# A change to a kernel

A Trainium2 kernel in raw Bass. Each change is traced through the code before it is run; then its result is given, and at the end why.

## The inputs

From the reference program:

~~~python
kernel_name = 'mk_seq_preln_d1_jaxref_r4_864439'
_drawn_inputs = setup_inputs
def setup_inputs(seed: int=0):
    np.random.seed(seed)
    _w = jnp.asarray
    def _L0_attn_setup():
        import jax, jax.numpy as jnp
        import numpy as np
        EPS = 1e-08
        def elu_feature_map(x):
            return jax.nn.elu(x) + 1.0
        key = jax.random.key(seed)
        ks = jax.random.split(key, 5)
        B, S, D = (2, 1024, 256)
        scale = 1.0 / np.sqrt(D).astype(np.float32)
        x = jax.random.normal(ks[0], (B, S, D), dtype=jnp.float32)
        Wq = jax.random.normal(ks[1], (D, D), dtype=jnp.float32) * scale
        Wk = jax.random.normal(ks[2], (D, D), dtype=jnp.float32) * scale
        Wv = jax.random.normal(ks[3], (D, D), dtype=jnp.float32) * scale
        Wo = jax.random.normal(ks[4], (D, D), dtype=jnp.float32) * scale
        return {'x': x, 'Wq': Wq, 'Wk': Wk, 'Wv': Wv, 'Wo': Wo}
    _L0_attn_in = _L0_attn_setup()
    def _L0_ffn_setup():
        import jax, jax.numpy as jnp
        import numpy as np
        E, H, I = (8, 256, 128)
        NG, TKG, TOPK = (4, 2, 4)
        SCALE = 2.5
        def _mlp(x, wg, wu, wd):
            return jax.nn.silu(x @ wg) * (x @ wu) @ wd
        key = jax.random.key(seed)
        ks = jax.random.split(key, 8)
        s = 0.02
        return {'hidden_states': jax.random.normal(ks[0], (32, 64, H), jnp.float32), 'gate_w': jax.random.normal(ks[1], (E, H), jnp.float32) * np.float32(np.sqrt(2.0 / H)), 'correction_bias': jnp.zeros((E,), jnp.float32), 'Wg': jax.random.normal(ks[2], (E, H, I), jnp.float32) * s, 'Wu': jax.random.normal(ks[3], (E, H, I), jnp.float32) * s, 'Wd': jax.random.normal(ks[4], (E, I, H), jnp.float32) * s, 'Wg_s': jax.random.normal(ks[5], (H, I), jnp.float32) * s, 'Wu_s': jax.random.normal(ks[6], (H, I), jnp.float32) * s, 'Wd_s': jax.random.normal(ks[7], (I, H), jnp.float32) * s}
    _L0_ffn_in = _L0_ffn_setup()
    _d = {'L0_attn_x': _L0_attn_in['x'], 'L0_attn_Wq': _L0_attn_in['Wq'], 'L0_attn_Wk': _L0_attn_in['Wk'], 'L0_attn_Wv': _L0_attn_in['Wv'], 'L0_attn_Wo': _L0_attn_in['Wo'], 'L0_ffn_gate_w': _L0_ffn_in['gate_w'], 'L0_ffn_correction_bias': _L0_ffn_in['correction_bias'], 'L0_ffn_Wg': _L0_ffn_in['Wg'], 'L0_ffn_Wu': _L0_ffn_in['Wu'], 'L0_ffn_Wd': _L0_ffn_in['Wd'], 'L0_ffn_Wg_s': _L0_ffn_in['Wg_s'], 'L0_ffn_Wu_s': _L0_ffn_in['Wu_s'], 'L0_ffn_Wd_s': _L0_ffn_in['Wd_s']}
    _x0 = _d['L0_attn_x']
    _d['L0_attn_x'] = jax.random.normal(jax.random.fold_in(jax.random.key(seed), 1), (16, 512, 256), dtype=_x0.dtype)
    del _x0
    return _d
def setup_inputs(seed=0):
    import zlib
    import numpy as np
    out = dict(_drawn_inputs(seed))
    spreads = {'L0_ffn_correction_bias': (0.0, 0.8)}
    factors = {'L0_attn_Wq': 4.311,
     'L0_ffn_gate_w': 4.889,
     'L0_ffn_Wg': 3.602,
     'L0_ffn_Wu': 3.56,
     'L0_ffn_Wd': 3.563,
     'L0_ffn_Wg_s': 4.876,
     'L0_ffn_Wu_s': 4.775,
     'L0_ffn_Wd_s': 4.799}
    for name, (base, spread) in spreads.items():
        noise = np.random.default_rng([zlib.crc32(name.encode()), seed]).standard_normal(out[name].shape)
        drawn = base * np.exp(spread * noise) if base else spread * noise
        out[name] = jnp.asarray(drawn.astype(out[name].dtype))
    for name, factor in factors.items():
        out[name] = (out[name] * factor).astype(out[name].dtype)
    return out
~~~

## The kernel

This version passes the check below. Parts that the changes do not touch are left out, as marked.

~~~python
import concourse.bass as bass
from concourse import mybir
from contextlib import ExitStack
import numpy as np
B, S, D = 16, 512, 256
H, DH = 16, 16
E, FF = 8, 128
GROUPS, TOP_GROUPS, TOP_K = 4, 2, 4
ROUTE_SCALE = 2.5
LN_EPS, ATT_EPS, ROUTE_EPS = 1e-5, 1e-8, 1e-20
P = 128
SUBS = S // P
RG = P // SUBS
KC = D // P
MH = P // DH
PAIRS = H // 2
PER_G = E // GROUPS
SLOTS = E + 1
HALF = SUBS // 2
ET, HR, CW, SM, XB = 3, 3, 4, 8, 3
BANKS = 6
WARM = 16
BEGIN, END = 3, B
STEP = {
# ... lines 25 to 56 left out
FIRST = {
# ... lines 58 to 65 left out
        up.3.0 k_turn.1.2
        """,
    "ACT": """
        piece.0.0 piece.1.0 turn.1.0 turn.0.0 piece.3.0 piece.2.0 k.0.0 q.0.0 k.1.0 piece.4.0 q_split.0.0
        v.1.0 q.1.0 mask.1.0 piece.5.0 v.0.0 mask.3.0 ln1_apply.0.1 k_turn.0.0 mask.5.0 mask.7.0 k_turn.1.0
        turn.0.1 turn.1.1 wide.0.0 q_split.1.0 piece.7.0 mask.9.0 mask.11.0 mask.15.0 mask.13.0 wide.1.0
        k.0.1 q.0.1 piece.6.0 q_split.0.1 at.0.0 piece.8.0 mask.1.1 at.1.0 mask.3.1 q.1.1 k.1.1 wide.0.1
        mask.5.1 k_turn.1.1 v.1.1 mask.7.1 k_turn.0.1 v.0.1 q_split.1.1 mask.11.1 turn.2.0 mask.9.1 turn.3.0
        piece.9.0 ln1_apply.0.2 mask.15.1 gate.0.0 mask.13.1 gate.1.0 turn.0.2 turn.1.2 route.0.0 gate.2.0
        k.0.2 q.0.2 wide.1.1 q_split.0.2 split.0.0 k_split.0.2 k.1.2 v.1.2 k_turn.0.2 at.0.1 at.1.1 v.0.2
        k_split.1.2 q.1.2 split.1.0 split.2.0 gate.3.0 gate.4.0 gate.5.0 k_turn.1.2 split.4.0 split.5.0
        split.3.0 wide.1.2 q_split.1.2
        """,
    "POOL": """
        rstd1.0.0 piece.1.0 piece.2.0 rstd1.0.1 piece.3.0 piece.4.0 mask.1.0 piece.5.0 qk.0.0 mask.3.0
        mask.7.0 mask.5.0 qk.1.0 piece.7.0 mask.11.0 mask.9.0 mask.15.0 mask.13.0 at.0.0 qk.0.1 at.1.0
        mask.3.1 mask.1.1 piece.8.0 mask.5.1 rstd2.0.0 mask.7.1 qk.1.1 rstd1.0.2 piece.9.0 mask.15.1
        mask.9.1 mask.13.1 mask.11.1 k_split.0.2 split.0.0 piece.6.0 weigh.1.0 qk.0.2 split.1.0 weigh.2.0
        qk.1.2 at.1.1 split.2.0 at.0.1 weigh.4.0 weigh.5.0 weigh.3.0 rstd2.0.1
        """,
    "DVE": """
# ... lines 87 to 95 left out
        ln2_apply.0.1 blocks.1.1 mask.7.2 mask.6.2 ln1_stats.0.3 gate.8.0 q_split.1.2 gate.7.0
        """,
    "SP": """
        load_x.0.0 consts.0.0 piece.0.0 piece.1.0 piece.3.0 piece.2.0 load_x.0.1 piece.5.0 piece.9.0
        piece.4.0 piece.6.0 load_x.0.2 piece.7.0 small.0.0 piece.8.0 cw_store.0.0 cw_load.0.0 cw_load.1.0
        cw_load.2.0 cw_load.4.0 load_x.0.3 cw_load.3.0
        """,
}
LAST = {
# ... lines 105 to 147 left out
BANK = {
# ... lines 149 to 158 left out
BANKED = ("turn", "v", "k", "q", "k_turn", "state", "scores", "o", "wo", "router", "gate", "up")
def entries(text):
    return [(name, int(i), int(n)) for name, i, n in (entry.split(".") for entry in text.split())]
def program(engine):
    step = entries(STEP[engine])
    middle = [(name, i, t - lag) for t in range(BEGIN, END) for name, i, lag in step if 0 <= t - lag < B]
    return entries(FIRST[engine]) + middle + entries(LAST[engine])
def slot_weights(i, b):
    return (i + 1) % SLOTS if b == B - 1 else i
def fills(name, i):
    if name == "scores":
        return [("scores", 4 * i + g) for g in range(4)]
    if name == "values":
        return [("o", i // 2)] if i % 2 == 0 else []
    return [(name, i)] if name in BANKED else []
def nth(engine, names, per=1):
    count, table = 0, {}
    for name, i, b in program(engine):
        if name in names:
            count += per
            table[name, i, b] = count
    return table
def nth_of(engine, name, i, per=1):
    batches = [b for other, j, b in program(engine) if (other, j) == (name, i)]
    return {b: per * (n + 1) for n, b in enumerate(batches)}
def fill_counts():
    count, table = 0, {}
    for name, i, b in program("PE"):
        if name == "scores":
            for g in range(4):
                count += 1
                table["scores", 4 * i + g, b] = count
        elif name in BANKED or name in ("values", "inter"):
            count += 1
            table[name, i, b] = count
    return table
def bank_uses():
    count, table = [0] * BANKS, {}
    for name, i, b in program("PE"):
        for use in fills(name, i):
            count[BANK[use]] += 1
            table[use + (b,)] = count[BANK[use]]
    return table
FILLED, USES = fill_counts(), bank_uses()
TURNED = [{b for name, j, b in program("PE") if (name, j) == part} for part in (("turn", 0), ("turn", 2), ("k_turn", 0))]
def linear_attention_moe(nc, x, w_qkvo, w_gate_up, w_down, w_router, bias, consts, out):
    f32, f32r = mybir.dt.float32, mybir.dt.float32r
    ALU, ACT, AX = mybir.AluOpType, mybir.ActivationFunctionType, mybir.AxisListType
    ctx = ExitStack()
    with ctx:
        def sb(name, shape, dt=f32):
            return ctx.enter_context(nc.sbuf_tensor(name, shape, dt))
        def ps(name, shape):
            return ctx.enter_context(nc.psum_tensor(name, shape, f32))
        def sem(name):
            return ctx.enter_context(nc.semaphore(name))
        wa_hi, wa_lo = (sb(f"wa_{n}", [P, KC, 4 * D], f32r) for n in ("hi", "lo"))
        wg_hi, wg_lo = (sb(f"wg_{n}", [P, SLOTS, 2, KC, FF], f32r) for n in ("hi", "lo"))
        wd_hi, wd_lo = (sb(f"wd_{n}", [P, SLOTS, D], f32r) for n in ("hi", "lo"))
        wr = sb("wr", [P, KC, RG])
        bias_sb = sb("bias_sb", [P, E])
        cst = sb("cst", [P, CONST_COLS])
# ... lines 221 to 228 left out
        x_mid = [sb(f"x_mid{i}", [P, SUBS, D]) for i in range(2)]
        xa_hi, xa_lo = (sb(f"xa_{n}", [P, KC, S], f32r) for n in ("hi", "lo"))
        at_hi, at_lo = (sb(f"at_{n}", [P, KC, S], f32r) for n in ("hi", "lo"))
        num_t = sb("num_t", [P, KC, S])
        norm2 = num_t[:, :, :].rearrange("p k (a d) -> p (k a) d", d=D)
        xt_hi, xt_lo = ([sb(f"xt_{n}{i}", [P, KC, S], f32r) for i in range(2)] for n in ("hi", "lo"))
# ... lines 235 to 238 left out
        k_hi, k_lo = (sb(f"k_{n}", [P, KC, S], f32r) for n in ("hi", "lo"))
        q_hi, q_lo = (sb(f"q_{n}", [P, 2, S], f32r) for n in ("hi", "lo"))
# ... lines 241 to 251 left out
        minus_mean, veps1, rstd1, shift1 = (sb(n, [P, SUBS]) for n in ("minus_mean", "veps1", "rstd1", "shift1"))
        veps2, rstd2 = (sb(n, [P, SUBS]) for n in ("veps2", "rstd2"))
        compare = sb("compare", [P, S // DH, DH + 1])
        def compared(n):
            return compare[:, 0:SUBS * n, 0:2 * n].rearrange("p (s a) (t b) -> p s a t b", s=SUBS, t=2)
# ... lines 257 to 266 left out
        cw_all = sb("cw_all", [P, CW, S])
        et = sb("et", [P, ET, S])
        h_hi, h_lo = (sb(f"h_{n}", [P, HR, S], f32r) for n in ("hi", "lo"))
        bank = [ps(f"bank{i}", [P, S]) for i in range(BANKS)]
        y_bank = [ps(f"y_bank{i}", [P, 2, D]) for i in range(2)]
        cw_dram = nc.dram_tensor("cw_dram", [2, E, S], f32, kind="Internal").ap()
        x_dram = [nc.dram_tensor(f"x{i}_dram", [2, SUBS * D, P], f32, kind="Internal").ap() for i in (1, 2)]
        k_dram = nc.dram_tensor("k_dram", [2, KC * (SUBS - 1) * P, P], f32, kind="Internal").ap()
        x_v = x.rearrange("b (s p) d -> b p s d", p=P)
        out_v = out.rearrange("b (s p) d -> b p s d", p=P)
        cst_in, small_in, zeros_set = sem("cst_in"), sem("small_in"), sem("zeros_set")
        split_hi, SPLIT_HI = sem("split_hi"), nth("ACT", ("piece",))
        attn_split, SPLIT_DVE = sem("attn_split"), nth("DVE", ("piece",))
        split_lo, SPLIT_POOL = sem("split_lo"), nth("POOL", ("piece",))
        x_half = sem("x_half")
        x_loaded = [sem(f"x_loaded{i}") for i in range(XB)]
        out_sent = [sem(f"out_sent{i}") for i in range(2)]
        cw_stored = sem("cw_stored")
        cw_loaded = [sem(f"cw_loaded{i}") for i in range(CW)]
        cw_last = [sem(f"cw_last{i}") for i in range(E - CW)]
        filled = sem("filled")
        drained = [sem(f"drained{i}") for i in range(BANKS)]
        down_done, half_done = sem("down_done"), sem("half_done")
        DOWN = nth("PE", ("down",))
        shift_ready, SHIFT = sem("shift_ready"), nth("POOL", ("rstd1",))
        rstd1_ready = sem("rstd1_ready")
# ... lines 293 to 301 left out
        EXPO = nth("ACT", ("k", "q"))
# ... lines 303 to 306 left out
        UNSPLIT = min(b for _, _, b in K_HI)
# ... lines 308 to 322 left out
        y_drained, Y_DRAINED = sem("y_drained"), nth("DVE", ("result",), 2)
# ... lines 324 to 329 left out
        GOT = [nth_of("SP", "get", i, 16) for i in range(3)]
# ... lines 331 to 333 left out
        def wait_for(eng, s, value):
            if value > shown.get((id(eng), id(s)), 0):
                eng.wait_ge(s, value)
                shown[id(eng), id(s)] = value
        def wait(eng, s, table, name, i, b):
            if b >= 0:
                wait_for(eng, s, table[name, i, b])
        def wait_filled(eng, name, i, b):
            wait(eng, filled, FILLED, name, i, b)
        def wait_drained(eng, name, i, b):
            if b >= 0:
                wait_for(eng, drained[BANK[name, i]], USES[name, i, b])
        def wait_free(eng, use, b):
            n = USES[use + (b,)] - 1
            if n > 0:
                wait_for(eng, drained[BANK[use]], n)
        def wait_blocks(eng, i, b):
            n = BLOCKED["blocks", i, b] - 1
            if n > 0:
                wait_for(eng, put_done, 64 * n)
            else:
                for j in range(4):
                    wait_filled(eng, "scores", j, UNSPLIT - 1)
        def wait_weighed(eng, i, b):
            if ("weigh", i, b) in WEIGHED:
                wait_for(eng, weighed, WEIGHED["weigh", i, b])
            else:
                wait_for(eng, weighed_dve, WEIGHED_DVE["weigh", i, b])
        def wait_h_lo(eng, i, b):
            if ("split", i, b) in H_LO:
                wait_for(eng, h_lo_done, H_LO["split", i, b])
            else:
                wait_for(eng, h_lo_dve, H_LO_DVE["split", i, b])
        def cw_extra(k):
            return scores[:, k - CW, :, :].rearrange("p a q -> p (a q)")
        def cw_buffer(eng, i, b):
            k = slot_weights(i, b) - 1
            if b == B - 1 and k >= CW:
                wait_for(eng, cw_last[k - CW], 16)
                return cw_extra(k)
            n = E * b + k
            wait_for(eng, cw_loaded[n % CW], 16 * (n // CW + 1))
            return cw_all[:, n % CW, :]
        def wait_at(eng, i, b):
            if b < 0:
                return
            if ("at", i, b) in AT_LO:
                wait_for(eng, at_lo_done, AT_LO["at", i, b])
            else:
                wait_for(eng, at_lo_pool, AT_POOL["at", i, b])
        def wait_normal(eng, which, b):
            for i in (2 * which, 2 * which + 1):
                if b in TURNED[which]:
                    wait_drained(eng, "turn", i, b)
                else:
                    wait_for(eng, taken_lo, TAKEN_LO["take", i, b])
        def slot(b, e, n):
            return divmod(SLOTS * b + e - n, SLOTS)
        GU = 2 * KC * FF
        staging = ([cw_all[:, 2 * j:2 * j + 2, :].rearrange("p a n -> p (a n)") for j in range(2)]
                   + [scores[:, 2 * j:2 * j + 2, :, :].rearrange("p a h n -> p (a h n)") for j in range(4)]
                   + [x_mid[1 - j][:, :, :].rearrange("p s d -> p (s d)") for j in range(2)])
        PIECES = [(w_qkvo[:, kc], 4 * D, wa_hi[:, kc], wa_lo[:, kc]) for kc in range(KC)]
        for s in range(0, SLOTS, 2):
            n = min(2, SLOTS - s)
            PIECES.append((w_gate_up[:, s * GU:(s + n) * GU], n * GU,
# ... lines 400 to 403 left out
            PIECES.append((w_down[:, s * D:(s + n) * D], n * D,
                           wd_hi[:, s:s + n].rearrange("p s n -> p (s n)"),
                           wd_lo[:, s:s + n].rearrange("p s n -> p (s n)")))
        NP, NS = len(PIECES), len(staging)
        staged = [sem(f"staged{n}") for n in range(NP)]
        GATE_PIECE = [KC + i // 2 for i in range(SLOTS)]
        DOWN_PIECE = [KC + (SLOTS + 1) // 2 + i // 4 for i in range(SLOTS)]
        def wait_split(eng, n):
            if ("piece", n, 0) in SPLIT_DVE:
                wait_for(eng, attn_split, SPLIT_DVE["piece", n, 0])
            else:
                wait_for(eng, split_lo, SPLIT_POOL["piece", n, 0])
        block = ctx.enter_context(nc.Block())
        @block.sync
        def _(sp):
            def load_x(b):
                wait_drained(sp, "wo", 0, b - XB)
                wait_drained(sp, "wo", 1, b - XB)
                if b == 0:
                    sp.dma_start(x_in[0][:, 0:HALF, :], x_v[0][:, 0:HALF, :]).then_inc(x_half, 16)
                    sp.dma_start(x_in[0][:, HALF:SUBS, :], x_v[0][:, HALF:SUBS, :]).then_inc(x_loaded[0], 16)
                else:
                    sp.dma_start(x_in[b % XB][:, :, :], x_v[b]).then_inc(x_loaded[b % XB], 16)
            for name, i, b in program("SP"):
                if name == "load_x":
                    load_x(b)
                elif name == "consts":
                    sp.dma_start(cst[:, :], consts).then_inc(cst_in, 16)
                elif name == "small":
                    sp.dma_start(bias_sb[:, :], bias.partition_broadcast(P)).then_inc(small_in, 16)
                    sp.dma_start(wr[:, :, :], w_router).then_inc(small_in, 16)
                elif name == "piece":
                    if i >= NS:
                        wait_split(sp, i - NS)
                    src, cols, _, _ = PIECES[i]
                    sp.dma_start(staging[i % NS][:, 0:cols], src).then_inc(staged[i], 16)
                elif name == "cw_store":
                    sp.wait_ge(cw_turned, b + 1)
                    for g in range(SUBS):
                        sp.dma_start(cw_dram[b % 2][:, g * P:(g + 1) * P], cw_t[RG * g:RG * g + E, :])\
                            .then_inc(cw_stored, 16)
                elif name == "cw_load":
                    sp.wait_ge(cw_stored, 64 * b + 64)
                    if b == 0:
                        for n in range(NS, NP):
                            wait_split(sp, n)
                    if b == B - 1 and i >= CW:
                        for j in range(SUBS):
# ... lines 452 to 467 left out
                elif name == "get":
                    sp.wait_ge(put_done, PUT["put", i, b])
                    if i == 2:
                        wait_filled(sp, "state", 0, b - 1)
                        wait_filled(sp, "state", 1, b - 1)
                        sp.dma_start(k_tok[:, :, :, :].rearrange("p m c d -> p (m c) d"),
                                     k_dram[b % 2].rearrange("(n p) d -> p n d", p=P)).then_inc(got[2], 16)
                    else:
                        sp.dma_start(landed[i].rearrange("p s k n -> p (s k) n"),
                                     x_dram[i][b % 2].rearrange("(n p) d -> p n d", p=P)).then_inc(got[i], 16)
                elif name == "store":
                    for j in range(2):
                        half = slice(j * HALF, (j + 1) * HALF)
                        sp.wait_ge(y_drained, Y_DRAINED["result", 0, b] - 1 + j)
                        sp.dma_start(out_v[b][:, half, :], x_mid[b % 2][:, half, :]).then_inc(out_sent[b % 2], 16)
            sp.wait_ge(out_sent[0], 32 * (B // 2))
            sp.wait_ge(out_sent[1], 32 * (B // 2))
        @block.scalar
        def _(act):
            def weights_high(n):
                _, cols, hi, _ = PIECES[n]
                act.wait_ge(staged[n], 16)
                nc.scalar.activation(hi, staging[n % NS][:, 0:cols], ACT.Copy).then_inc(split_hi, 1)
            act.wait_ge(zeros_set, 1)
            nc.scalar.activation(warm[:, :], power, ACT.Tanh)
            for name, i, b in program("ACT"):
                if name == "piece":
                    weights_high(i)
                elif name == "ln1_apply":
                    act.wait_ge(shift_ready, SHIFT["rstd1", 0, b])
                    wait_drained(act, "k", 1, b - 1)
                    wait_drained(act, "q", 1, b - 1)
# ... lines 500 to 560 left out
                elif name == "k_split":
                    act.wait_ge(drained[BANK["k", i]], USES["k", i, b])
                    wait_filled(act, "scores", 8 * i + 3, b - 1)
                    wait_filled(act, "scores", 8 * i + 7, b - 1)
                    nc.scalar.activation(k_hi[:, i, :], kf[:, i, :], ACT.Copy).then_inc(k_hi_done, 1)
                elif name == "k_turn":
                    act.wait_ge(filled, FILLED["k_turn", i, b])
                    wait_filled(act, "state", i, b - 1)
                    nc.scalar.activation(k_tok[:, i, :, :].rearrange("p c d -> p (c d)"),
                                         bank[BANK["k_turn", i]][:, 0:(SUBS - 1) * P], ACT.Copy)\
                        .then_inc(drained[BANK["k_turn", i]], 1)
                elif name == "mask":
                    if b == 0:
                        wait_split(act, KC + (i % SM) // 2)
                    act.wait_ge(filled, FILLED["scores", i, b])
                    wait_filled(act, "values", (i // 4 - 2) % 4, b if i >= 8 else b - 1)
                    nc.scalar.activation(scores[:, i % SM, :, :].rearrange("p h q -> p (h q)"),
# ... lines 578 to 610 left out
        def _(pool):
            nc.gpsimd.memset(power, -0.5).then_inc(zeros_set, 1)
            nc.gpsimd.memset(v_win[:, :, :, 1, :], 0.0).then_inc(zeros_set, 1)
            nc.gpsimd.memset(cw[:, :, :], 0.0).then_inc(zeros_set, 1)
            pool.wait_ge(zeros_set, 1)
            for name, i, b in program("POOL"):
                if name == "piece":
                    pool.wait_ge(split_hi, SPLIT_HI["piece", i, 0])
                    _, cols, hi, lo = PIECES[i]
                    nc.gpsimd.tensor_tensor(lo, staging[i % NS][:, 0:cols], hi.bitcast(f32), ALU.subtract)\
                        .then_inc(split_lo, 1)
                elif name == "rstd1":
                    pool.wait_ge(var1_ready, VAR1["ln1_stats", 0, b])
                    wait(pool, norm1_ready, NORM1, "ln1_apply", 0, b - 1)
                    nc.gpsimd.tensor_tensor(rstd1[:, :], veps1[:, :], power, ALU.pow).then_inc(rstd1_ready, 1)
                    pool.wait_ge(rstd1_ready, b + 1)
                    nc.gpsimd.tensor_tensor(shift1[:, :], minus_mean[:, :], rstd1[:, :], ALU.mult)\
                        .then_inc(shift_ready, 1)
                elif name == "take":
                    pool.wait_ge(taken_hi, TAKEN_HI["take", i, b])
                    dst, hi = (xa_lo, xa_hi) if i < 2 else (xt_lo[b % 2], xt_hi[b % 2])
                    nc.gpsimd.tensor_tensor(dst[:, i % 2, :].rearrange("p (s n) -> p s n", n=P),
                                            landed[i // 2][:, :, i % 2, :],
                                            hi[:, i % 2, :].bitcast(f32).rearrange("p (s n) -> p s n", n=P),
                                            ALU.subtract).then_inc(taken_lo, 1)
                elif name == "k_split":
                    pool.wait_ge(k_hi_done, K_HI["k_split", i, b])
                    nc.gpsimd.tensor_tensor(k_lo[:, i, :], kf[:, i, :], k_hi[:, i, :].bitcast(f32), ALU.subtract)\
                        .then_inc(k_lo_done, 1)
                elif name == "rstd2":
                    pool.wait_ge(var2_ready, VAR2["ln2_stats", 0, b])
                    wait(pool, norm2_ready, NORM2, "ln2_apply", 0, b - 1)
                    nc.gpsimd.tensor_tensor(rstd2[:, :], veps2[:, :], power, ALU.pow).then_inc(rstd2_ready, 1)
                elif name == "qk":
                    pool.wait_ge(cum_done, CUM["cum", i, b])
                    pool.wait_ge(drained[BANK["q", i]], USES["q", i, b])
                    nc.gpsimd.tensor_tensor(cum[:, i, :], cum[:, i, :], qf[:, i, :], ALU.mult).then_inc(qk_done, 1)
                elif name == "mask":
                    pool.wait_ge(drained[BANK["scores", i]], USES["scores", i, b])
                    nc.gpsimd.tensor_tensor(scores[:, i % SM, :, :], scores[:, i % SM, :, :],
                                            causal.unsqueeze(1).broadcast_to([P, 4, P]), ALU.mult).then_inc(masked, 1)
                elif name == "at":
                    pool.wait_ge(at_hi_done, AT_HI["at", i, b])
                    nc.gpsimd.tensor_tensor(at_lo[:, i, :], num_t[:, i, :], at_hi[:, i, :].bitcast(f32), ALU.subtract)\
                        .then_inc(at_lo_pool, 1)
                elif name == "weigh":
                    weights = cw_buffer(pool, i, b)
                    pool.wait_ge(drained[BANK["up", i]], USES["up", i, b])
                    nc.gpsimd.tensor_tensor(et[:, i % ET, :], et[:, i % ET, :], weights, ALU.mult).then_inc(weighed, 1)
                elif name == "split":
                    pool.wait_ge(h_hi_done, H_HI["split", i, b])
                    nc.gpsimd.tensor_tensor(h_lo[:, i % HR, :], et[:, i % ET, :], h_hi[:, i % HR, :].bitcast(f32),
                                            ALU.subtract).then_inc(h_lo_done, 1)
        @block.vector
        def _(dve):
            pair = sig_c[:, :, :].rearrange("p s (g t) -> p s g t", t=PER_G)
            own = [0]
            def link(ins):
                own[0] += 1
                ins.then_inc(chain, 1)
                dve.wait_ge(chain, own[0])
            def layernorm_stats(src, mv, veps, ready, loaded=None, value=0):
                for s in range(SUBS):
                    if loaded is not None and s == HALF:
                        dve.wait_ge(loaded, value)
                    last = nc.vector.bn_stats(stats[:, s, :], src[:, s, :])
                link(last)
                for j in range(SUBS):
                    last = nc.vector.bn_aggr(mv[:, j, :], stats[:, j, :])
                link(last)
                nc.vector.tensor_scalar(veps[:, :], mv[:, :, 1], LN_EPS, None, ALU.add).then_inc(ready, 1)
            def beaten(values, n, cmp, before, rank):
                other = values.unsqueeze(2).broadcast_to([P, SUBS, n, n])
                own_v = values.unsqueeze(3).broadcast_to([P, SUBS, n, n])
                nc.vector.tensor_tensor(cmp[:, :, :, 0, :], other, own_v, ALU.is_gt)
                link(nc.vector.tensor_tensor(cmp[:, :, :, 1, :], other, own_v, ALU.is_equal))
                link(nc.vector.tensor_tensor(cmp[:, :, :, 1, :], cmp[:, :, :, 1, :],
                                             before.unsqueeze(1).broadcast_to([P, SUBS, n, n]), ALU.mult))
                link(nc.vector.tensor_reduce(rank[:, :, :], cmp[:, :, :, :, :].rearrange("p s a t b -> p (s a) (t b)"),
                                             AX.X, ALU.add))
            link(nc.vector.memset(compare[:, :, DH:DH + 1], ATT_EPS))
            for name, i, b in program("DVE"):
# ... lines 693 to 707 left out
                elif name == "ln1_apply":
                    dve.wait_ge(shift_ready, SHIFT["rstd1", 0, b])
                    for s in range(SUBS):
                        last = nc.vector.tensor_scalar(norm1[:, s, :], x_in[b % XB][:, s, :], rstd1[:, s:s + 1],
                                                       shift1[:, s:s + 1], ALU.mult, ALU.add)
                    last.then_inc(norm1_ready, 1)
                    dve.wait_ge(cst_in, 16)
                elif name == "turn":
                    dve.wait_ge(turn_hi, TURN_HI["turn", i, b])
                    dst, hi = (xa_lo, xa_hi) if i < 2 else (xt_lo[b % 2], xt_hi[b % 2])
                    nc.vector.tensor_tensor(dst[:, i % 2, :], bank[BANK["turn", i]][:, :],
                                            hi[:, i % 2, :].bitcast(f32), ALU.subtract)\
                        .then_inc(drained[BANK["turn", i]], 1)
                elif name in ("k", "q"):
                    dve.wait_ge(exp_done, EXPO[name, i, b])
# ... lines 723 to 761 left out
                        last = nc.vector.transpose(blocks[:, j * n:(j + 1) * n], src[:, j, 0:n])
                    last.then_inc(blocked, 1)
                elif name == "state":
                    dve.wait_ge(filled, FILLED["state", i, b])
                    wait_filled(dve, "inter", 2 * i, b - 1)
                    wait_filled(dve, "inter", 2 * i + 1, b - 1)
                    nc.vector.tensor_tensor(st[:, i, :, :].rearrange("p c (g n) -> p c g n", g=4),
# ... lines 769 to 778 left out
                    nc.vector.tensor_tensor(st[:, i, 2, :], st[:, i, 1, :], st[:, i, 2, :], ALU.add)\
                        .then_inc(state_done, 1)
                elif name == "cum":
                    dve.wait_ge(drained[BANK["k", i]], USES["k", i, b])
                    wait(dve, rden_spread, SPREAD, "spread", i, b - 1)
                    nc.vector.tensor_tensor_scan(cum[:, i, :], one.broadcast_to([P, S]), kf[:, i, :], 0.0,
                                                 ALU.mult, ALU.add).then_inc(cum_done, 1)
                elif name == "mask":
                    if b == 0:
                        wait_split(dve, KC + (i % SM) // 2)
                    dve.wait_ge(filled, FILLED["scores", i, b])
                    wait_filled(dve, "values", (i // 4 - 2) % 4, b if i >= 8 else b - 1)
                    nc.vector.tensor_tensor(scores[:, i % SM, :, :],
# ... lines 792 to 794 left out
                elif name == "den":
                    dve.wait_ge(qk_done, QK["qk", i, b])
                    wait(dve, rden_wide, WIDE, "wide", i, b - 1)
                    link(nc.vector.transpose(block_t, cum[:, i, :].rearrange("p (a d) -> p a d", d=DH)))
                    link(nc.vector.tensor_reduce(den[:, :], compare[:, :, :], AX.X, ALU.add))
# ... lines 800 to 900 left out
                elif name == "split":
                    dve.wait_ge(h_hi_done, H_HI["split", i, b])
                    nc.vector.tensor_tensor(h_lo[:, i % HR, :], et[:, i % ET, :], h_hi[:, i % HR, :].bitcast(f32),
                                            ALU.subtract).then_inc(h_lo_dve, 1)
                elif name == "result":
                    for j in range(2):
                        if j == 0:
                            dve.wait_ge(half_done, b + 1)
                        else:
                            dve.wait_ge(down_done, DOWN["down", SLOTS - 1, b])
                        xm = x_mid[b % 2][:, 2 * j:2 * j + 2, :]
                        nc.vector.tensor_tensor(xm, xm, y_bank[j][:, :, :], ALU.add).then_inc(y_drained, 1)
        @block.tensor
        def _(pe):
            def product(dst, lhs, rhs, first, last, shared=False):
                (lh, ll), (rh, rl) = lhs, rhs
                for n, (l, r) in enumerate(((lh, rh), (lh, rl), (ll, rh))):
                    ins = nc.tensor.matmul(dst, l, r, start=first and n == 0, stop=last and n == 2,
                                           skip_group_check=shared)
                return ins
            def cols(parts, *index):
                return tuple(p[index] for p in parts)
            WA, WG, WD = (wa_hi, wa_lo), (wg_hi, wg_lo), (wd_hi, wd_lo)
            XA, AT = (xa_hi, xa_lo), (at_hi, at_lo)
            ALL = slice(None)
            pe.wait_ge(cst_in, 16)
            for n in range(WARM):
                nc.tensor.transpose(bank[BANK["turn", 0]][:, 0:P], ident, ident)
            for name, i, b in program("PE"):
                XT = (xt_hi[b % 2], xt_lo[b % 2])
# ... lines 931 to 942 left out
                elif name == "down":
                    wait_h_lo(pe, i, b)
                    if i == 0:
                        wait(pe, y_drained, Y_DRAINED, "result", 0, b - 1)
                    if b == 0:
                        wait_split(pe, DOWN_PIECE[i])
                    for s in range(SUBS):
                        last = product(y_bank[s // 2][:, s % 2, :],
                                       (h_hi[:, i % HR, s * P:(s + 1) * P], h_lo[:, i % HR, s * P:(s + 1) * P]),
                                       cols(WD, ALL, slot_weights(i, b), ALL), i == 0 and s % 2 == 0, i == SLOTS - 1, shared=True)
                        if i == SLOTS - 1 and s == HALF - 1:
                            last.then_inc(half_done, 1)
                    last.then_inc(down_done, 1)
                elif name == "warm":
                    for _ in range(i):
                        nc.tensor.transpose(y_bank[0][:, 0, 0:P], ident, ident)
                elif name == "turn":
                    norm = norm1 if i < 2 else norm2
                    if i < 2:
                        pe.wait_ge(norm1_ready, NORM1["ln1_apply", 0, b])
                    else:
                        pe.wait_ge(norm2_ready, NORM2["ln2_apply", 0, b])
# ... lines 965 to 968 left out
                elif name in ("v", "wo"):
# ... lines 970 to 972 left out
                        wait_at(pe, 0, b)
                        wait_at(pe, 1, b)
                    if b == 0:
                        for n in range(KC):
                            wait_split(pe, n)
                    src = XA if name == "v" else AT
                    w0 = 2 * D if name == "v" else 3 * D
# ... lines 980 to 1081 left out
C_IDENT = 0
C_CAUSAL = C_IDENT + P
C_BLOCK = C_CAUSAL + P
C_EO = C_BLOCK + P
C_TIE_E = C_EO + 2
C_TIE_G = C_TIE_E + E * E
C_ONE = C_TIE_G + GROUPS * GROUPS
CONST_COLS = C_ONE + 1
def constants():
    c = np.zeros((P, CONST_COLS), np.float32)
    p = np.arange(P)
    c[:, C_IDENT:C_IDENT + P] = np.eye(P)
    c[:, C_CAUSAL:C_CAUSAL + P] = p[None, :] >= p[:, None]
    c[:, C_BLOCK:C_BLOCK + P] = (p[:, None] // DH) == (p[None, :] // DH)
    c[:, C_EO] = (p // DH) % 2 == 0
    c[:, C_EO + 1] = (p // DH) % 2 == 1
    for at, n in ((C_TIE_E, E), (C_TIE_G, GROUPS)):
        c[:, at:at + n * n] = (np.arange(n)[None, :] < np.arange(n)[:, None]).reshape(-1)
    c[:, C_ONE] = 1.0
    return c
def kernel(**inputs):
# ... lines 1103 to 1106 left out
    gate = np.concatenate([g["ffn_Wg_s"][None], g["ffn_Wg"]])
    up = np.concatenate([g["ffn_Wu_s"][None], g["ffn_Wu"]])
    down = np.concatenate([g["ffn_Wd_s"][None], g["ffn_Wd"]])
# ... lines 1110 to 1121 left out
    for name, v in arrays.items():
        v = np.ascontiguousarray(v)
        ins[f"in_{name}"] = v
        args.append(nc.dram_tensor(f"in_{name}", v.shape, mybir.dt.from_np(v.dtype), kind="ExternalInput").ap())
    args.append(nc.dram_tensor("out_y", (B, S, D), mybir.dt.float32, kind="ExternalOutput").ap())
# ... lines 1127 to 1130 left out
~~~

## The check

Each version is built for the chip and then run in the instruction-level simulator with its race detector on. The run must end, and the outputs must be finite and agree with the reference within bounds. A version can fail by a data race, a semaphore race, a deadlock, NaN or inf, wrong values, a read of memory that it has not written, or a refusal by the build. The simulator fills memory that was never written with NaN and refuses most reads of bytes that still belong to an earlier tile. The race detector takes semaphore waits and drains, with what follows from them, as order. Queue order serves between TensorE's matmuls and transposes, except in the row-tile case below; on another engine it does not order a compute instruction's write after an earlier compute instruction's read, whatever the distance. It also counts as data races, when nothing orders them, two engines on one PSUM bank and 32-partition quadrant, reads included; two matmuls from different row tiles of one tiling mode into one bank and quadrant; and two Pool instructions in which different Q7 cores both read or both write the same 16 partitions, the cores being counted from each operand's start partition. A wait on an engine's compute instruction covers its earlier compute instructions. Most reads of SBUF or PSUM bytes last written under another tensor's name are refused, padding included.

## Change 1, to the kernel above

~~~diff
--- before.py
+++ after.py
@@ -66,21 +66,21 @@
         up.3.0 k_turn.1.2
         """,
     "ACT": """
-        piece.0.0 piece.1.0 turn.1.0 turn.0.0 piece.3.0 piece.2.0 k.0.0 q.0.0 k.1.0 piece.4.0 q_split.0.0
-        v.1.0 q.1.0 mask.1.0 piece.5.0 v.0.0 mask.3.0 ln1_apply.0.1 k_turn.0.0 mask.5.0 mask.7.0 k_turn.1.0
-        turn.0.1 turn.1.1 wide.0.0 q_split.1.0 piece.7.0 mask.9.0 mask.11.0 mask.15.0 mask.13.0 wide.1.0
-        k.0.1 q.0.1 piece.6.0 q_split.0.1 at.0.0 piece.8.0 mask.1.1 at.1.0 mask.3.1 q.1.1 k.1.1 wide.0.1
+        piece.0.0 piece.1.0 piece.2.0 piece.3.0 turn.1.0 turn.0.0 piece.5.0 piece.4.0 k.0.0 q.0.0 k.1.0 piece.6.0 q_split.0.0
+        v.1.0 q.1.0 mask.1.0 piece.7.0 v.0.0 mask.3.0 ln1_apply.0.1 k_turn.0.0 mask.5.0 mask.7.0 k_turn.1.0
+        turn.0.1 turn.1.1 wide.0.0 q_split.1.0 piece.9.0 mask.9.0 mask.11.0 mask.15.0 mask.13.0 wide.1.0
+        k.0.1 q.0.1 piece.8.0 q_split.0.1 at.0.0 piece.10.0 mask.1.1 at.1.0 mask.3.1 q.1.1 k.1.1 wide.0.1
         mask.5.1 k_turn.1.1 v.1.1 mask.7.1 k_turn.0.1 v.0.1 q_split.1.1 mask.11.1 turn.2.0 mask.9.1 turn.3.0
-        piece.9.0 ln1_apply.0.2 mask.15.1 gate.0.0 mask.13.1 gate.1.0 turn.0.2 turn.1.2 route.0.0 gate.2.0
+        piece.11.0 ln1_apply.0.2 mask.15.1 gate.0.0 mask.13.1 gate.1.0 turn.0.2 turn.1.2 route.0.0 gate.2.0
         k.0.2 q.0.2 wide.1.1 q_split.0.2 split.0.0 k_split.0.2 k.1.2 v.1.2 k_turn.0.2 at.0.1 at.1.1 v.0.2
         k_split.1.2 q.1.2 split.1.0 split.2.0 gate.3.0 gate.4.0 gate.5.0 k_turn.1.2 split.4.0 split.5.0
         split.3.0 wide.1.2 q_split.1.2
         """,
     "POOL": """
-        rstd1.0.0 piece.1.0 piece.2.0 rstd1.0.1 piece.3.0 piece.4.0 mask.1.0 piece.5.0 qk.0.0 mask.3.0
-        mask.7.0 mask.5.0 qk.1.0 piece.7.0 mask.11.0 mask.9.0 mask.15.0 mask.13.0 at.0.0 qk.0.1 at.1.0
-        mask.3.1 mask.1.1 piece.8.0 mask.5.1 rstd2.0.0 mask.7.1 qk.1.1 rstd1.0.2 piece.9.0 mask.15.1
-        mask.9.1 mask.13.1 mask.11.1 k_split.0.2 split.0.0 piece.6.0 weigh.1.0 qk.0.2 split.1.0 weigh.2.0
+        rstd1.0.0 piece.1.0 piece.2.0 piece.3.0 piece.4.0 rstd1.0.1 piece.5.0 piece.6.0 mask.1.0 piece.7.0 qk.0.0 mask.3.0
+        mask.7.0 mask.5.0 qk.1.0 piece.9.0 mask.11.0 mask.9.0 mask.15.0 mask.13.0 at.0.0 qk.0.1 at.1.0
+        mask.3.1 mask.1.1 piece.10.0 mask.5.1 rstd2.0.0 mask.7.1 qk.1.1 rstd1.0.2 piece.11.0 mask.15.1
+        mask.9.1 mask.13.1 mask.11.1 k_split.0.2 split.0.0 piece.8.0 weigh.1.0 qk.0.2 split.1.0 weigh.2.0
         qk.1.2 at.1.1 split.2.0 at.0.1 weigh.4.0 weigh.5.0 weigh.3.0 rstd2.0.1
         """,
     "DVE": """
@@ -96,8 +96,8 @@
         ln2_apply.0.1 blocks.1.1 mask.7.2 mask.6.2 ln1_stats.0.3 gate.8.0 q_split.1.2 gate.7.0
         """,
     "SP": """
-        load_x.0.0 consts.0.0 piece.0.0 piece.1.0 piece.3.0 piece.2.0 load_x.0.1 piece.5.0 piece.9.0
-        piece.4.0 piece.6.0 load_x.0.2 piece.7.0 small.0.0 piece.8.0 cw_store.0.0 cw_load.0.0 cw_load.1.0
+        load_x.0.0 consts.0.0 piece.0.0 piece.1.0 piece.2.0 piece.3.0 consts.1.0 piece.5.0 piece.4.0 load_x.0.1 piece.7.0 piece.11.0
+        piece.6.0 piece.8.0 load_x.0.2 piece.9.0 small.0.0 piece.10.0 cw_store.0.0 cw_load.0.0 cw_load.1.0
         cw_load.2.0 cw_load.4.0 load_x.0.3 cw_load.3.0
         """,
 }
@@ -274,7 +274,7 @@
         k_dram = nc.dram_tensor("k_dram", [2, KC * (SUBS - 1) * P, P], f32, kind="Internal").ap()
         x_v = x.rearrange("b (s p) d -> b p s d", p=P)
         out_v = out.rearrange("b (s p) d -> b p s d", p=P)
-        cst_in, small_in, zeros_set = sem("cst_in"), sem("small_in"), sem("zeros_set")
+        ident_in, cst_in, small_in, zeros_set = sem("ident_in"), sem("cst_in"), sem("small_in"), sem("zeros_set")
         split_hi, SPLIT_HI = sem("split_hi"), nth("ACT", ("piece",))
         attn_split, SPLIT_DVE = sem("attn_split"), nth("DVE", ("piece",))
         split_lo, SPLIT_POOL = sem("split_lo"), nth("POOL", ("piece",))
@@ -390,10 +390,13 @@
         def slot(b, e, n):
             return divmod(SLOTS * b + e - n, SLOTS)
         GU = 2 * KC * FF
-        staging = ([cw_all[:, 2 * j:2 * j + 2, :].rearrange("p a n -> p (a n)") for j in range(2)]
+        NA = 2 * KC
+        staging = ([cw_all[:, j, :] for j in range(NA)]
                    + [scores[:, 2 * j:2 * j + 2, :, :].rearrange("p a h n -> p (a h n)") for j in range(4)]
-                   + [x_mid[1 - j][:, :, :].rearrange("p s d -> p (s d)") for j in range(2)])
-        PIECES = [(w_qkvo[:, kc], 4 * D, wa_hi[:, kc], wa_lo[:, kc]) for kc in range(KC)]
+                   + [x_mid[1 - j][:, :, :].rearrange("p s d -> p (s d)") for j in range(2)]
+                   + [cw_all[:, 0:2, :].rearrange("p a n -> p (a n)"), cw_all[:, 2, :]])
+        PIECES = [(w_qkvo[:, kc, cs], 2 * D, wa_hi[:, kc, cs], wa_lo[:, kc, cs])
+                  for cs in (slice(0, 2 * D), slice(2 * D, 4 * D)) for kc in range(KC)]
         for s in range(0, SLOTS, 2):
             n = min(2, SLOTS - s)
             PIECES.append((w_gate_up[:, s * GU:(s + n) * GU], n * GU,
@@ -404,10 +407,10 @@
             PIECES.append((w_down[:, s * D:(s + n) * D], n * D,
                            wd_hi[:, s:s + n].rearrange("p s n -> p (s n)"),
                            wd_lo[:, s:s + n].rearrange("p s n -> p (s n)")))
-        NP, NS = len(PIECES), len(staging)
+        NP, NS = len(PIECES), len(staging) - 2
         staged = [sem(f"staged{n}") for n in range(NP)]
-        GATE_PIECE = [KC + i // 2 for i in range(SLOTS)]
-        DOWN_PIECE = [KC + (SLOTS + 1) // 2 + i // 4 for i in range(SLOTS)]
+        GATE_PIECE = [NA + i // 2 for i in range(SLOTS)]
+        DOWN_PIECE = [NA + (SLOTS + 1) // 2 + i // 4 for i in range(SLOTS)]
         def wait_split(eng, n):
             if ("piece", n, 0) in SPLIT_DVE:
                 wait_for(eng, attn_split, SPLIT_DVE["piece", n, 0])
@@ -428,15 +431,21 @@
                 if name == "load_x":
                     load_x(b)
                 elif name == "consts":
-                    sp.dma_start(cst[:, :], consts).then_inc(cst_in, 16)
+                    if i == 0:
+                        sp.dma_start(cst[:, 0:C_CAUSAL], consts[:, 0:C_CAUSAL]).then_inc(ident_in, 16)
+                    else:
+                        sp.dma_start(cst[:, C_CAUSAL:], consts[:, C_CAUSAL:]).then_inc(cst_in, 16)
                 elif name == "small":
                     sp.dma_start(bias_sb[:, :], bias.partition_broadcast(P)).then_inc(small_in, 16)
                     sp.dma_start(wr[:, :, :], w_router).then_inc(small_in, 16)
                 elif name == "piece":
-                    if i >= NS:
-                        wait_split(sp, i - NS)
+                    if i == NS:
+                        wait_split(sp, 0)
+                        wait_split(sp, 1)
+                    elif i > NS:
+                        wait_split(sp, 2)
                     src, cols, _, _ = PIECES[i]
-                    sp.dma_start(staging[i % NS][:, 0:cols], src).then_inc(staged[i], 16)
+                    sp.dma_start(staging[i][:, 0:cols], src).then_inc(staged[i], 16)
                 elif name == "cw_store":
                     sp.wait_ge(cw_turned, b + 1)
                     for g in range(SUBS):
@@ -475,19 +484,23 @@
                     else:
                         sp.dma_start(landed[i].rearrange("p s k n -> p (s k) n"),
                                      x_dram[i][b % 2].rearrange("(n p) d -> p n d", p=P)).then_inc(got[i], 16)
+                elif name == "store" and b == B - 1:
+                    for j in range(SUBS):
+                        sp.wait_ge(y_drained, Y_DRAINED["result", 0, b] - 1 + j)
+                        sp.dma_start(out_v[b][:, j, :], x_mid[b % 2][:, j, :]).then_inc(out_sent[b % 2], 16)
                 elif name == "store":
                     for j in range(2):
                         half = slice(j * HALF, (j + 1) * HALF)
                         sp.wait_ge(y_drained, Y_DRAINED["result", 0, b] - 1 + j)
                         sp.dma_start(out_v[b][:, half, :], x_mid[b % 2][:, half, :]).then_inc(out_sent[b % 2], 16)
             sp.wait_ge(out_sent[0], 32 * (B // 2))
-            sp.wait_ge(out_sent[1], 32 * (B // 2))
+            sp.wait_ge(out_sent[1], 32 * (B // 2) + 32)
         @block.scalar
         def _(act):
             def weights_high(n):
                 _, cols, hi, _ = PIECES[n]
                 act.wait_ge(staged[n], 16)
-                nc.scalar.activation(hi, staging[n % NS][:, 0:cols], ACT.Copy).then_inc(split_hi, 1)
+                nc.scalar.activation(hi, staging[n][:, 0:cols], ACT.Copy).then_inc(split_hi, 1)
             act.wait_ge(zeros_set, 1)
             nc.scalar.activation(warm[:, :], power, ACT.Tanh)
             for name, i, b in program("ACT"):
@@ -571,7 +584,7 @@
                         .then_inc(drained[BANK["k_turn", i]], 1)
                 elif name == "mask":
                     if b == 0:
-                        wait_split(act, KC + (i % SM) // 2)
+                        wait_split(act, NA + (i % SM) // 2)
                     act.wait_ge(filled, FILLED["scores", i, b])
                     wait_filled(act, "values", (i // 4 - 2) % 4, b if i >= 8 else b - 1)
                     nc.scalar.activation(scores[:, i % SM, :, :].rearrange("p h q -> p (h q)"),
@@ -617,7 +630,7 @@
                 if name == "piece":
                     pool.wait_ge(split_hi, SPLIT_HI["piece", i, 0])
                     _, cols, hi, lo = PIECES[i]
-                    nc.gpsimd.tensor_tensor(lo, staging[i % NS][:, 0:cols], hi.bitcast(f32), ALU.subtract)\
+                    nc.gpsimd.tensor_tensor(lo, staging[i][:, 0:cols], hi.bitcast(f32), ALU.subtract)\
                         .then_inc(split_lo, 1)
                 elif name == "rstd1":
                     pool.wait_ge(var1_ready, VAR1["ln1_stats", 0, b])
@@ -679,6 +692,14 @@
                     last = nc.vector.bn_aggr(mv[:, j, :], stats[:, j, :])
                 link(last)
                 nc.vector.tensor_scalar(veps[:, :], mv[:, :, 1], LN_EPS, None, ALU.add).then_inc(ready, 1)
+            def last_result(b):
+                for s in range(SUBS):
+                    if s == 0:
+                        dve.wait_ge(half_done, b + 1)
+                    elif s == HALF:
+                        dve.wait_ge(down_done, DOWN["down", SLOTS - 1, b])
+                    xm = x_mid[b % 2][:, s, :]
+                    nc.vector.tensor_tensor(xm, xm, y_bank[s // 2][:, s % 2, :], ALU.add).then_inc(y_drained, 1)
             def beaten(values, n, cmp, before, rank):
                 other = values.unsqueeze(2).broadcast_to([P, SUBS, n, n])
                 own_v = values.unsqueeze(3).broadcast_to([P, SUBS, n, n])
@@ -711,7 +732,6 @@
                         last = nc.vector.tensor_scalar(norm1[:, s, :], x_in[b % XB][:, s, :], rstd1[:, s:s + 1],
                                                        shift1[:, s:s + 1], ALU.mult, ALU.add)
                     last.then_inc(norm1_ready, 1)
-                    dve.wait_ge(cst_in, 16)
                 elif name == "turn":
                     dve.wait_ge(turn_hi, TURN_HI["turn", i, b])
                     dst, hi = (xa_lo, xa_hi) if i < 2 else (xt_lo[b % 2], xt_hi[b % 2])
@@ -762,6 +782,7 @@
                         last = nc.vector.transpose(blocks[:, j * n:(j + 1) * n], src[:, j, 0:n])
                     last.then_inc(blocked, 1)
                 elif name == "state":
+                    wait_for(dve, cst_in, 16)
                     dve.wait_ge(filled, FILLED["state", i, b])
                     wait_filled(dve, "inter", 2 * i, b - 1)
                     wait_filled(dve, "inter", 2 * i + 1, b - 1)
@@ -779,13 +800,15 @@
                     nc.vector.tensor_tensor(st[:, i, 2, :], st[:, i, 1, :], st[:, i, 2, :], ALU.add)\
                         .then_inc(state_done, 1)
                 elif name == "cum":
+                    wait_for(dve, cst_in, 16)
                     dve.wait_ge(drained[BANK["k", i]], USES["k", i, b])
                     wait(dve, rden_spread, SPREAD, "spread", i, b - 1)
                     nc.vector.tensor_tensor_scan(cum[:, i, :], one.broadcast_to([P, S]), kf[:, i, :], 0.0,
                                                  ALU.mult, ALU.add).then_inc(cum_done, 1)
                 elif name == "mask":
-                    if b == 0:
-                        wait_split(dve, KC + (i % SM) // 2)
+                    wait_for(dve, cst_in, 16)
+                    if b == 0:
+                        wait_split(dve, NA + (i % SM) // 2)
                     dve.wait_ge(filled, FILLED["scores", i, b])
                     wait_filled(dve, "values", (i // 4 - 2) % 4, b if i >= 8 else b - 1)
                     nc.vector.tensor_tensor(scores[:, i % SM, :, :],
@@ -902,6 +925,8 @@
                     dve.wait_ge(h_hi_done, H_HI["split", i, b])
                     nc.vector.tensor_tensor(h_lo[:, i % HR, :], et[:, i % ET, :], h_hi[:, i % HR, :].bitcast(f32),
                                             ALU.subtract).then_inc(h_lo_dve, 1)
+                elif name == "result" and b == B - 1:
+                    last_result(b)
                 elif name == "result":
                     for j in range(2):
                         if j == 0:
@@ -923,7 +948,7 @@
             WA, WG, WD = (wa_hi, wa_lo), (wg_hi, wg_lo), (wd_hi, wd_lo)
             XA, AT = (xa_hi, xa_lo), (at_hi, at_lo)
             ALL = slice(None)
-            pe.wait_ge(cst_in, 16)
+            pe.wait_ge(ident_in, 16)
             for n in range(WARM):
                 nc.tensor.transpose(bank[BANK["turn", 0]][:, 0:P], ident, ident)
             for name, i, b in program("PE"):
@@ -973,7 +998,7 @@
                         wait_at(pe, 0, b)
                         wait_at(pe, 1, b)
                     if b == 0:
-                        for n in range(KC):
+                        for n in range(KC, NA):
                             wait_split(pe, n)
                     src = XA if name == "v" else AT
                     w0 = 2 * D if name == "v" else 3 * D
~~~

### Trace

1. The hunks in order.
- ACT, POOL and SP lists in `FIRST`: pieces renumbered (old n≥2 becomes n+2), pieces 2 and 3 added, `consts.1.0` added. The DVE list is unchanged.
- New semaphore `ident_in`.
- `NA = 4`; `staging` has 4 `cw_all` rows, 4 `scores` pairs, 2 `x_mid`, 2 further `cw_all` views; attention weights become four pieces of 512 columns.
- `NS = len(staging) - 2`; `GATE_PIECE`, `DOWN_PIECE` start at `NA`.
- SP: `consts` split at `C_CAUSAL`; new piece waits; `staging[i]`.
- SP: four stores for batch 15; `out_sent[1]` total plus 32.
- ACT, POOL: `staging[n]`; ACT mask wait uses `NA`.
- DVE: `last_result`; the `cst_in` wait moves from `ln1_apply` to `state`, `cum`, `mask`.
- PE: start waits on `ident_in`; v/wo wait on pieces 2, 3.

2. Piece shapes. `KC = 2`, `GU = 512`, `NP = 4 + 5 + 3 = 12`, `len(staging) = 12`, `NS = 10`. Pieces 0 and 1 hold columns 0:512 for kc 0 and 1; pieces 2 and 3 hold columns 512:1024; each fits one `cw_all` row of 512. Pieces 4 to 7 are 1024 columns in `scores` pairs; piece 8 is 512 columns in `x_mid[1]`; piece 9 is 1024 in `x_mid[0]`; piece 10 is 1024 in `cw_all[:, 0:2]`; piece 11 is 256 in `cw_all[:, 2]`. `DOWN_PIECE` gives 9, 10, 11 for slots 0-3, 4-7, 8. Every piece fits. No on-chip tensor is added, and three semaphores are (`ident_in`, two `staged`).

3. Who splits each piece. ACT lists all of 0 to 11 once. POOL lists 1 to 11 once; piece 0 is absent there, so `wait_split(…, 0)` resolves only through `SPLIT_DVE`. The DVE `piece` branch is in left-out lines (partly left out: kernel). For piece 0 both `staging[0]` and `staging[0 % NS]` name `cw_all[:, 0, :]`. POOL counts: pieces 1-7 give `split_lo` 1-7, piece 9 gives 8, piece 10 gives 9, piece 11 gives 10, piece 8 gives 11. ACT counts: pieces 0-3 give 1-4, piece 5 gives 5, piece 4 gives 6. The tables come from `nth`, so they follow the lists.

4. Reuse of `cw_all` for staging. Does piece 10 overwrite rows 0 and 1 under a reader? `wait_split(sp, 0)` and `wait_split(sp, 1)` precede it; Pool's read of piece 1 follows `split_hi`, so ACT's read is covered too. Piece 11 lands in row 2 after `wait_split(sp, 2)`, which is `split_lo >= 2`. At `cw_load` with `b == 0`, `range(NS, NP)` waits on pieces 10 and 11, so `split_lo >= 10`; that also covers Pool's piece 3 (count 3), the last reader of row 3. All four rows are released before a load lands.

5. Deadlock at the start? SP issues `load_x.0`, `consts.0`, pieces 0-3, `consts.1`, pieces 5, 4, `load_x.1`, piece 7 without a wait. Piece 11 then needs Pool's piece 2, which needs `rstd1.0.0` (DVE statistics of x0) and ACT's pieces 1 and 2, whose DMAs are already issued. ACT's pieces 0-3 need those DMAs and, before them, the start wait on `zeros_set`, raised by Pool's first memset. Pool's piece 4 comes before `rstd1.0.1` and needs ACT past `turn.1.0`, `turn.0.0` and piece 5; old Pool `piece.2.0` had the same position relative to old ACT `piece.3.0 piece.2.0`. The only new entries in these two queues are pieces 2 and 3 near the head; ACT's wait on their DMAs, and Pool's come behind `rstd1.0.0` and need ACT's halves of them. Piece 10 needs pieces 0 and 1, as old piece 8 needed piece 0. No cycle forms in the printed orders.

6. PE weight waits. v uses `w0 = 2 * D`, wo uses `3 * D`: columns 512:1024, pieces 2 and 3, matching `range(KC, NA)`. The k and q matmuls need columns 0:512, pieces 0 and 1. Their branch is left out; an unchanged `range(KC)` wait there would name exactly those pieces. The mask waits `NA + (i % SM) // 2` give pieces 4-7, the four `scores` pairs, for both ACT and DVE.

7. Constants. `ident` is columns 0:128, loaded by `consts.0` on `ident_in`; the warm-up transposes wait on it. `causal`, the block mask, `C_EO`, the tie tables and `one` arrive on `cst_in`. DVE's `state`, `cum` and `mask` wait once through `wait_for`. Pool reads `causal` first at `mask.1.0`, after `drained` from ACT's `mask.1.0`, which follows `filled` for scores 1; PE no longer waits on `cst_in`. The order now has to come from elsewhere, such as an earlier wait on `cst_in` by ACT or DVE. ACT's `q_split.0.0` precedes `mask.1.0` and may read `C_EO`. Its body and the DVE order are left out, so this suspicion is neither closed nor shown by the printed lines.

8. `last_result(15)`, PSUM. Trip s=0 reads `y_bank[0][:, 0]` after `half_done >= 16`, raised by the last matmul of s=1 at slot 8; s=1 reads the same bank, also complete. Meanwhile PE writes `y_bank[1]`, 2 KiB per partition, a separate bank. Trips 2 and 3 follow `down_done`. The four adds write disjoint rows of `x_mid[1]`, with one PSUM input each. Nothing collides here.

9. Counts on `y_drained`. `Y_DRAINED = nth("DVE", ("result",), 2)` is unchanged, so `Y_DRAINED["result", 0, b] = 2(b + 1)`: 2 for b=0, 16 for b=7, 32 for b=15. Before batch 15 the semaphore stands at 30. `last_result` raises it to 31, 32, 33, 34 for s = 0..3. The store waits on `32 - 1 + j` = 31, 32, 33, 34 for j = 0..3. Store j reads row j after add j. Is there an off-by-one? With base 30, add j gives 31 + j, equal to the wait. The counts match. PE's wait in `down` for b=15 uses batch 14, value 30, unchanged.

10. Counts on `out_sent[1]`. Odd batches 1..13 give 7 × 32 = 224; batch 15 gives 4 × 16 = 64; total 288 = `32 * 8 + 32`. The Trainium skill, DMA: Bandwidth & Descriptors, warns that a partial count on a semaphore shared by DMAs in flight can be met early. The final wait is on the full 288, so all stores have landed. A wait for reuse of `x_mid[1]` at 224 belongs to batch 15's own wo stage, which precedes its results and therefore its stores. The four destinations `out_v[15][:, j, :]` are disjoint, 1 KiB runs per partition.

11. Weighing. Shapes, staging reuse, queue order and both semaphore totals close on printed lines. The riskiest new access that can be traced is piece 10's DMA into `cw_all[:, 0:2]`, closed by `wait_split(sp, 0)` and `wait_split(sp, 1)`, with `cw_load` closed by the wait on pieces 10 and 11. The one open point is the ordering of ACT and Pool reads of `cst` after `cst_in`, now that PE waits only on `ident_in`; a gap there would be a data race, but no printed line establishes it. The forecast is a pass, with that race as the main alternative.

Verdict before the run: it passes the check (chance of passing: 57 in 100).

### Result

The version passed the check.

## Why change 1 passed

A near version failed with a data race:

~~~text
PsumBankConflict: PSUM bank conflict (core 0): DVE READ(y_bank0) and the earlier PE WRITE(y_bank0) both use PSUM bank 6, partitions 0-31, and nothing orders them: the earlier instruction is PE instruction #8039 and engine DVE is only synchronized with PE instructions through #8036.
Prior Instruction I-17615 :  PE Matmult out=[dt.float32@y_bank0_set+256:[[512, 128], [1, 256]]] in=[dt.float32r@wd_hi_set:[[2304, 128], [1, 256]], dt.float32r@h_lo_set+1152:[[1536, 128], [1, 128]]] start_tensor_calc=False stop_tensor_calc=True tile_size=(128, 128) tile_position=(0, 0)  update:S[half_done]++1
[cut]
~~~

From that version to this one:

~~~diff
--- before.py
+++ after.py
@@ -287,5 +287,5 @@
         filled = sem("filled")
         drained = [sem(f"drained{i}") for i in range(BANKS)]
-        down_done, half_done, quarter_done = sem("down_done"), sem("half_done"), sem("quarter_done")
+        down_done, half_done = sem("down_done"), sem("half_done")
         DOWN = nth("PE", ("down",))
         shift_ready, SHIFT = sem("shift_ready"), nth("POOL", ("rstd1",))
@@ -695,10 +695,8 @@
             def last_result(b):
                 for s in range(SUBS):
-                    if s == HALF - 1:
+                    if s == 0:
                         dve.wait_ge(half_done, b + 1)
-                    elif s == SUBS - 1:
+                    elif s == HALF:
                         dve.wait_ge(down_done, DOWN["down", SLOTS - 1, b])
-                    else:
-                        dve.wait_ge(quarter_done, s // 2 + 1)
                     xm = x_mid[b % 2][:, s, :]
                     nc.vector.tensor_tensor(xm, xm, y_bank[s // 2][:, s % 2, :], ALU.add).then_inc(y_drained, 1)
@@ -980,6 +978,4 @@
                         if i == SLOTS - 1 and s == HALF - 1:
                             last.then_inc(half_done, 1)
-                        elif i == SLOTS - 1 and b == B - 1 and s < SUBS - 1:
-                            last.then_inc(quarter_done, 1)
                     last.then_inc(down_done, 1)
                 elif name == "warm":
~~~

The tightest place is `last_result`, where VectorE reads `y_bank` while TensorE may still run the last slot of `down`. Each `y_bank[i]` is `[P, 2, D]` fp32, 2 × 256 × 4 = 2 KiB per partition, so both halves share one bank. The Trainium skill, PSUM — Partial Sum Buffer, states that two engines on one bank and quadrant collide even at disjoint columns; the check applies the same rule. Here `if s == 0` waits on `half_done`, raised by the last matmul of s=1, so all writes to `y_bank[0]` are complete. `elif s == HALF` waits on `down_done` before `y_bank[1]` is read.

The near version waited for s=0 only on `quarter_done`, raised after the s=0 product. VectorE then read columns 0:256 of `y_bank0` while the three matmuls of s=1 wrote columns 256:512. The message fits: bank 6, prior matmul `I-17615` at `y_bank0_set+256` carrying `half_done`, and DVE synchronized through #8036 against #8039, a gap of three, one `product`. On a chip that page gives a collision error and mostly wrong reads where the two accesses overlap in time (not run).

The staging reuse of `cw_all` is held by `wait_split(sp, 0)`, `wait_split(sp, 1)` and `wait_split(sp, 2)`.

The trace in hindsight. Step 8 decided it: both reads of `y_bank[0]` follow `half_done`, and `y_bank[1]` is a separate bank. Steps 9 and 10 recount correctly: waits 31 to 34 on `y_drained`, and 224 + 64 = 288 on `out_sent[1]`. Steps 3 and 6 rested on left-out lines (the DVE `piece` branch, the k and q waits), as did step 10's reuse wait at 224 and part of step 5's cycle check. Step 7 left the order of ACT and Pool reads of `cst` after `cst_in` open; the run shows the race detector found an order, though the lines giving it are not printed.

To carry over. When a PSUM evacuation is cut into finer pieces, compute which pieces share a 2 KiB bank, and check that the first read of a bank waits on the last matmul that can still write any column of it.
